# Graph network: GRU message passing, GCN, masked attention, hyperbolic layer

A Trainium2 kernel in raw Bass, and a series of changes to it. Each change is traced through the code, then its result is given.

The kernel takes 4096 nodes through a GRU layer, a GCN layer, masked attention and a hyperbolic layer, in eight chunks of 512 nodes. Every engine has its own instruction stream, and only semaphores order the streams; `Steps` turns a chunk and a step name into the count c times the number of names plus the position. An attention pass walks 16 columns of eight units: TensorE makes scores 11 heads ahead, VectorE masks 10 ahead, ScalarE exponentiates 6 ahead, and Pool builds mask biases `BIAS_LEAD` columns ahead. The same pass finishes the previous chunk through `post_steps`, which run at the end of slot (n, u) on VectorE and ScalarE and at entry 2n + half on Pool. The sync queue loads masks, queries and residuals, held back by counts such as `bias_ready` and `scores_ready`.

## The inputs

The reference program's inputs, by name, type and shape:

~~~text
x: float32 [4096, 128]
adj: float32 [4096, 4096]
L0_gnn_W_msg: float32 [128, 128]
L0_gnn_b_msg: float32 [128]
L0_gnn_W_ih: float32 [384, 128]
L0_gnn_W_hh: float32 [384, 128]
L0_gnn_b_ih: float32 [384]
L0_gnn_b_hh: float32 [384]
L1_gnn_weight: float32 [128, 128]
L1_gnn_bias: float32 [128]
L2_gnn_Wq: float32 [128, 128]
L2_gnn_bq: float32 [128]
L2_gnn_Wk: float32 [128, 128]
L2_gnn_bk: float32 [128]
L2_gnn_Wv: float32 [128, 128]
L2_gnn_bv: float32 [128]
L2_gnn_Ws: float32 [128, 128]
L2_gnn_bs: float32 [128]
L2_gnn_Wb: float32 [384, 1]
L3_gnn_weight: float32 [128, 128]
L3_gnn_bias: float32 [128]
~~~

## The kernel

This version passes the check below. Parts that the changes do not touch are left out, as marked.

~~~python
from contextlib import ExitStack
import concourse.bass as bass
from concourse import mybir
F32 = mybir.dt.float32
F32R = mybir.dt.float32r
BF16 = mybir.dt.bfloat16
ALU = mybir.AluOpType
ACT = mybir.ActivationFunctionType
AX = mybir.AxisListType
P = 128
N = 4096
CONSTS = 6
WEIGHTS = 19
TILES = N // P
CHUNK = 512
CHUNKS = N // CHUNK
TPC = CHUNK // P
SLOTS = 8
JPS = TILES // SLOTS
H, C = 4, 32
BLOCK = 1024
BLOCKS = N // BLOCK
COLS = TPC * BLOCKS
UPB = BLOCK // P
SCORE_SCALE = 1.0 / float(C) ** 0.5
MASKED = -1.0e30
LOWEST = -1.0e20
LN_EPS = 1e-5
MIN_NORM = 1e-15
MAX_NORM = 1.0 - 0.004
ARTANH_MAX = 1.0 - 1e-7
VECTOR_UNITS = (0, 2, 4, 6)
SCORE_LEAD = 11
MASK_LEAD = 10
EXP_LEAD = 6
BIAS_LEAD = 6
USE_LAG = 3
OUT_AT = 5
X3_AT = (6, 5)
MX_AT = (7, 5)
def is_zero(c):
    return isinstance(c, int) and c == 0
def head_ahead(c, n, u, lead, last_chunk):
    i = n * H + u // 2 + lead
    if i < COLS * H:
        return c, i // H, i % H
    return None if last_chunk else (c + 1, i // H - COLS, i % H)
class Steps:
    def __init__(self, *names):
        self.names = names
    def __call__(self, c, name):
        return c * len(self.names) + self.names.index(name) + 1
class TurnBanks:
    BANKS = (4, 5, 6)
# ... lines 55 to 67 left out
    def bank(self, use):
        return self.BANKS[self.uses.index(use) % len(self.BANKS)]
# ... lines 70 to 81 left out
TURN_BANKS = TurnBanks()
UNITS = [(n, u) for n in range(COLS) for u in range(UPB)]
BY_VECTOR = [n * UPB + u for n, u in UNITS if u in VECTOR_UNITS]
BY_SCALAR = [n * UPB + u for n, u in UNITS if u not in VECTOR_UNITS]
def build_program(nc, adj_cols, adj, x_tiles, x_t, w_msg, b_msg, w_ih, w_hh, b_ih, b_hh, w_gcn, b_gcn,
                  w_q, b_q, w_k, b_k, w_vs, b_vs, w_beta, w_hyp, b_hyp, out):
    x1_dram = nc.dram_tensor("x1_dram", [P, TILES * P], F32)
    x2_dram = nc.dram_tensor("x2_dram", [P, TILES * P], F32)
    root_dram = nc.dram_tensor("root_dram", [P, TILES * P], F32)
    x3_dram = nc.dram_tensor("x3_dram", [P, TILES * P], F32)
    q4_dram = nc.dram_tensor("q4_dram", [CHUNKS, 4, H, C, CHUNK], F32)
    k4_dram = nc.dram_tensor("k4_dram", [CHUNKS, 4, H, C, CHUNK], F32)
    with ExitStack() as ctx:
        def sb(name, shape, dt=F32):
            return ctx.enter_context(nc.sbuf_tensor(name, shape, dt))
        def sem(name):
            return ctx.enter_context(nc.semaphore(name))
# ... lines 99 to 113 left out
        def cut(n):
            taken[0] += n
            return small[:, taken[0] - n:taken[0]]
# ... lines 117 to 137 left out
        RING = SLOTS * JPS * CHUNK
# ... lines 139 to 159 left out
        bank = ctx.enter_context(nc.psum_tensor("bank", [P, 8, CHUNK], F32))
        def tiles(ap):
            return ap.rearrange("p (t f) -> p t f", f=P)
        def per_tile(row, n=TPC):
            return row.unsqueeze(1).to_broadcast([P, n, P])
# ... lines 165 to 176 left out
        GP = Steps("degree", "msg", "r", "z", "n_in", "n_hid", "y_turned", "x1_turned", "support")
        GA = Steps("agg", "msg", "r", "z", "n", "x1_t")
        GV = Steps("degree", "deg_on", "hn", "rhn", "npre", "diff", "zdiff", "nz", "y", "bn6", "bn", "x1", "dinv", "scaled")
        GG = Steps("deg_max", "deg_pow", "eps", "rstd")
# ... lines 181 to 183 left out
        CP = Steps("turned", "x2_turned", "k", "q", "vs")
        CA = Steps("agg", "x2_t", "k_hi", "q_hi")
        CV = Steps("self", "dinv", "y", "bn6", "bn", "x2", "k_lo", "q_lo", "v", "root")
        CG = Steps("x1_bias", "eps", "rstd")
# ... lines 188 to 198 left out
        tile_pe, tile_act, tile_dve, tile_pool = [sem(f"tile_{e}") for e in ("pe", "act", "dve", "pool")]
        TP = Steps("turned")
        TA = Steps("weights", "copied")
        TV = Steps("rowmax", "below", "wide", "out")
        TG = Steps("wsum", "pair", "rowsum", "noedge", "guard", "recip", "mix")
        att_pe, att_act, att_dve, att_pool = [sem(f"att_{e}") for e in ("pe", "act", "dve", "pool")]
        att_in, att_x3_out = sem("att_in"), sem("att_x3_out")
        AP_ = Steps("x3_turned", "mx")
        AA = Steps("ez", "x3_t", "mx", "ln_a", "ln_b", "tanh", "ln_c", "ln_d")
        AV = Steps("zz", "one_ez", "beta", "bn6", "bn", "x3", "xx", "mm", "mh", "hh")
        AG = Steps("zo", "zr", "z", "diff", "sum", "root_b", "y", "eps", "rstd", "x3sq", "mxsq", "mxhb",
# ... lines 210 to 215 left out
        HP = Steps("turned")
        HA = Steps("agg", "uu", "tanh", "ln_a", "ln_b", "w", "ww", "tanh2")
        HV = Steps("y", "bn6", "bn", "out")
        HG = Steps("un", "un_max", "p", "un_inv", "fac", "wn", "wn_max", "p2", "wn_inv", "f2", "fh", "eps", "rstd")
        block = ctx.enter_context(nc.Block())
        @block.sync
        def _(sp):
# ... lines 223 to 239 left out
            def load_mask(c, m, fresh):
                t, b = m // BLOCKS, m % BLOCKS
                if not (fresh and m < 2):
                    sp.wait_ge(bias_ready, c * COLS + m - 1)
                sp.dma_start(adj_in[:, m % 2, :],
                             adj[bass.ds((c * TPC + t) * P, P), b * BLOCK:(b + 1) * BLOCK]
                             ).then_inc(adj_landed[m % 2], 16)
            def load_queries(c, t, fresh):
                if not (fresh and t < 2):
                    sp.wait_ge(scores_ready, (c * TPC + t - 1) * BLOCKS * H)
                for g in range(4):
                    sp.dma_start(parts[g * C:(g + 1) * C, t % 2, :].bitcast(F32).rearrange("p (h n) -> p h n", h=H),
                                 q4_dram[bass.ds(c, 1), g, :, :, t * P:(t + 1) * P].rearrange("o h c n -> (o c) h n")
                                 ).then_inc(q4_landed[t % 2], 16)
            def attention_loads(c, first):
                for m in range(COLS):
                    if m % BLOCKS == 0:
                        load_queries(c, m // BLOCKS, first)
                    load_mask(c, m, first)
                    if m == 8 and not first:
                        load_residuals(c - 1)
                    if m == 15 and not first:
                        store_x3(c - 1)
            def load_residuals(c):
                if not is_zero(c):
                    sp.wait_ge(att_pool, AG(c - 1, "xt"))
                    sp.wait_ge(att_x3_out, 16 * c)
                sp.dma_start(x2_g, x2_dram[:, bass.ds(c * CHUNK, CHUNK)]).then_inc(att_in, 16)
                sp.dma_start(root_g, root_dram[:, bass.ds(c * CHUNK, CHUNK)]).then_inc(att_in, 16)
            def store_x3(c):
                sp.wait_ge(att_dve, AV(c, "x3"))
                sp.dma_start(x3_dram[:, bass.ds(c * CHUNK, CHUNK)], x3_g).then_inc(att_x3_out, 16)
            sp.wait_ge(ring_multiplied, 2 * CHUNKS * SLOTS)
            sp.wait_ge(gcn_dve, CV(CHUNKS - 1, "root"))
# ... lines 274 to 295 left out
        def _(pe):
            def turn4(dst_bank, src):
                for t in range(4):
                    last = pe.transpose(bank[:, dst_bank, t * P:(t + 1) * P], src[:, t * P:(t + 1) * P], ident[:, :])
                return last
            def product(layer, c, hooks):
                stat = stat_x if layer == 0 else stat_s
                for s in range(SLOTS):
                    pe.wait_ge(ring_landed[s], 16 * (layer * CHUNKS + c + 1))
                    for j in range(JPS):
                        jt = s * JPS + j
                        mm_ = pe.matmul(bank[:, 0, :], stat[:, jt, :], ring[:, s, j, :], start=(jt == 0),
                                        stop=(jt == TILES - 1))
                    mm_.then_inc(ring_multiplied, 1)
                    for hook in hooks.get(s, ()):
                        hook()
            def degree(c):
                pe.wait_ge(ring_summed, (c + 1) * SLOTS)
                for t in range(TPC):
                    for half_ in range(2):
                        last = pe.matmul(bank[:, 7, t:t + 1], colsum[:, half_ * CHUNK + t * P:half_ * CHUNK + (t + 1) * P],
                                         ones, start=(half_ == 0), stop=(half_ == 1))
                last.then_inc(gru_pe, 1)
            def message(c):
                pe.wait_ge(gru_act, GA(c, "agg"))
                pe.matmul(bank[:, 2, :], wmsg, agg_t, start=True, stop=True).then_inc(gru_pe, 1)
            def gates(c):
                pe.wait_ge(gru_act, GA(c, "msg"))
                pe.wait_ge(gru_xt_in, 16 * (c + 1))
                for g in range(2):
                    pe.matmul(bank[:, 3 + g, :], wih[:, g * P:(g + 1) * P], msg_t, start=True, stop=False)
                    pe.matmul(bank[:, 3 + g, :], whh[:, g * P:(g + 1) * P], xt_in, start=False,
                              stop=True).then_inc(gru_pe, 1)
                pe.matmul(bank[:, 5, :], wih[:, 2 * P:3 * P], msg_t, start=True, stop=True).then_inc(gru_pe, 1)
                pe.matmul(bank[:, 6, :], whh[:, 2 * P:3 * P], xt_in, start=True, stop=True).then_inc(gru_pe, 1)
            def turn_y(c):
                pe.wait_ge(gru_dve, GV(c, "y"))
                turn4(7, y_t).then_inc(gru_pe, 1)
            def turn_x1(c):
                pe.wait_ge(gru_dve, GV(c, "x1"))
                turn4(7, x_new).then_inc(gru_pe, 1)
            def support(c):
                pe.wait_ge(gru_act, GA(c, "x1_t"))
                for t in range(TPC):
                    last = pe.matmul(bank[:, 1, t * P:(t + 1) * P], x_new_t[:, t * P:(t + 1) * P], wgcn[:, :],
                                     start=True, stop=True)
                last.then_inc(gru_pe, 1)
            def gru_hooks(c, support_at=SLOTS - 1):
                return {0: [lambda: degree(c), lambda: message(c)], 1: [lambda: gates(c)], 3: [lambda: turn_y(c)],
                        5: [lambda: turn_x1(c)], support_at: [lambda: support(c)]}
            def turn_agg(c):
                pe.wait_ge(gcn_act, CA(c, "agg"))
                turn4(1, agg_t).then_inc(gcn_pe, 1)
            def turn_x2(c):
                pe.wait_ge(gcn_dve, CV(c, "x2"))
                turn4(1, x_new).then_inc(gcn_pe, 1)
            def project(c):
                pe.wait_ge(gcn_act, CA(c, "x2_t"))
                pe.matmul(bank[:, 3, :], wk[:, :], x_new_t, start=True, stop=True).then_inc(gcn_pe, 1)
                pe.matmul(bank[:, 4, :], wq[:, :], x_new_t, start=True, stop=True).then_inc(gcn_pe, 1)
                for t in range(TPC):
                    last = pe.matmul(bank[:, 5 + t // 2, (t % 2) * 256:(t % 2) * 256 + 256],
                                     x_new_t[:, t * P:(t + 1) * P], wvs[:, :], start=True, stop=True)
                last.then_inc(gcn_pe, 1)
            def gcn_hooks(c):
                return {0: [lambda: turn_agg(c)], 4: [lambda: turn_x2(c)], 5: [lambda: project(c)]}
            def run(hooks):
                for s in sorted(hooks):
                    for hook in hooks[s]:
                        hook()
# ... lines 366 to 372 left out
            pe.wait_ge(gru_act, GA(CHUNKS - 1, "agg"))
            pe.wait_ge(gru_dve, GV(CHUNKS - 2, "scaled"))
            hooks = gru_hooks(CHUNKS - 1, support_at=6)
            hooks[6] = hooks[6] + [lambda: pe.wait_ge(gru_dve, GV(CHUNKS - 1, "scaled"))]
            product(1, 0, hooks)
            with pe.Fori(1, CHUNKS) as c:
# ... lines 379 to 407 left out
            def turn_unit(c, n, u, first):
                if u == 0:
                    pe.wait_ge(exp_ready, (c * COLS + n) * H + H)
                turn_bank(c, first, ("unit", n, u))
                b_ = TURN_BANKS.bank(("unit", n, u))
                for h in range(H):
                    last = pe.transpose(bank[:, b_, h * P:(h + 1) * P], cols[:, n % 4, h, u * P:(u + 1) * P],
                                        ident[:, :])
                last.then_inc(unit_turned, 1)
# ... lines 417 to 430 left out
            def turn_out(c, t, body_c, first, use):
                pe.wait_ge(tile_act, TA(c * TPC + t, "copied"))
                turn_bank(body_c, first, use)
                turn4(TURN_BANKS.bank(use), o_t).then_inc(tile_pe, 1)
            def turn_x3(c, dst, body_c=None):
                pe.wait_ge(att_dve, AV(c, "x3"))
                if body_c is not None:
                    turn_bank(body_c, False, ("x3",))
                turn4(dst, x3_g).then_inc(att_pe, 1)
            def mobius_product(c, dst, body_c=None):
                pe.wait_ge(att_act, AA(c, "x3_t"))
                if body_c is not None:
                    turn_bank(body_c, False, ("mx",))
                for t in range(TPC):
                    last = pe.matmul(bank[:, dst, t * P:(t + 1) * P], x3_t[:, t * P:(t + 1) * P], whyp[:, :],
                                     start=True, stop=True)
                last.then_inc(att_pe, 1)
            def attention(c, first, last_chunk):
                for n in range(COLS):
                    for u in range(UPB):
                        ahead = head_ahead(c, n, u, SCORE_LEAD, last_chunk)
                        if u % 2 == 0 and ahead:
                            scores(*ahead, False)
                        turn_unit(c, n, u, first)
                        k = n * UPB + u
                        if k >= USE_LAG:
                            attend(c, k - USE_LAG, first)
                        if u == OUT_AT and n % BLOCKS == 0:
                            if n > 0:
                                turn_out(c, n // BLOCKS - 1, c, first, ("out", n))
                            elif not first:
                                turn_out(c - 1, TPC - 1, c, first, ("out", 0))
                        if (n, u) == X3_AT and not first:
                            turn_x3(c - 1, TURN_BANKS.bank(("x3",)), c)
                        if (n, u) == MX_AT and not first:
                            mobius_product(c - 1, TURN_BANKS.bank(("mx",)), c)
                for k in range(COLS * UPB - USE_LAG, COLS * UPB):
                    attend(c, k, first)
# ... lines 469 to 476 left out
            def turn_u(c):
                pe.wait_ge(hyp_act, HA(c, "agg"))
                turn4(1, agg_t).then_inc(hyp_pe, 1)
            last = CHUNKS - 1
            pe.wait_ge(att_pool, AG(last - 1, "xt"))
            def final_out():
                pe.wait_ge(tile_act, TA(last * TPC + TPC - 1, "copied"))
                turn4(1, o_t).then_inc(tile_pe, 1)
            product(2, 0, {0: [final_out], 2: [lambda: turn_x3(last, 2)], 3: [lambda: mobius_product(last, 3)],
                           6: [lambda: pe.wait_ge(att_pool, AG(last, "xt"))]})
            with pe.Fori(1, CHUNKS) as c:
                pe.wait_ge(hyp_act, HA(c - 1, "agg"))
# ... lines 489 to 491 left out
        def _(act):
# ... lines 493 to 505 left out
            def gru(c, first):
                if not first:
                    act.wait_ge(gru_dve, GV(c - 1, "y"))
                    act.wait_ge(gru_x1_out, 16 * c)
                act.dma_start(xt_in, x_t[:, bass.ds(c * CHUNK, CHUNK)]).then_inc(gru_xt_in, 16)
# ... lines 511 to 517 left out
                act.activation(z_t, bank[:, 4, :], ACT.Tanh, bias=brz[:, 1:2], scale=0.5).then_inc(gru_act, 1)
                act.wait_ge(gru_dve, GV(c, "npre"))
                act.activation(n_t, hn_t, ACT.Tanh, bias=bih[:, 2:3]).then_inc(gru_act, 1)
                act.wait_ge(gru_dve, GV(c, "x1"))
                act.dma_start(x1_dram[:, bass.ds(c * CHUNK, CHUNK)], x_new).then_inc(gru_x1_out, 16)
                act.wait_ge(gru_pe, GP(c, "x1_turned"))
# ... lines 524 to 561 left out
            def exponent(c, m, h):
                t, b = m // BLOCKS, m % BLOCKS
                if h == 0:
                    act.wait_ge(shift_ready, c * COLS + m + 1)
                piece = cols[:, m % 4, h, :]
                i = b * H + h
                act.activation(piece, piece, ACT.Exp, bias=shift[:, t % 2, i:i + 1], scale=SCORE_SCALE,
                               accum_out=blocksum[:, t % 2, i:i + 1]).then_inc(exp_ready, 1)
            def copy_unit(c, n, u, first):
                k = n * UPB + u
                act.wait_ge(unit_turned, c * COLS * UPB + k + 1)
                if not (first and k < 4):
                    act.wait_ge(unit_used, c * COLS * UPB + k - 3)
                act.activation(turned[:, k % 4, :], bank[:, TURN_BANKS.bank(("unit", n, u)), :],
                               ACT.Copy).then_inc(unit_copied_act, 1)
            def block_weights(c, t):
                g = c * TPC + t
                act.wait_ge(tile_dve, TV(g, "below"))
                act.activation(mix, mix, ACT.Exp, scale=SCORE_SCALE).then_inc(tile_act, 1)
            def copy_out(c, t):
                g = c * TPC + t
                act.wait_ge(unit_used, (g + 1) * BLOCKS * UPB)
                if not is_zero(g):
                    act.wait_ge(tile_pe, TP(g - 1, "turned"))
                act.activation(o_t, bank[:, 7, :], ACT.Copy).then_inc(tile_act, 1)
            def post_steps(c, x3_bank, mx_bank, wide_free):
                def beta_exp():
                    act.wait_ge(att_dve, AV(c, "zz"))
                    act.activation(ez, zz, ACT.Exp, scale=-1.0).then_inc(att_act, 1)
                def copy_x3():
                    act.wait_ge(att_pe, AP_(c, "x3_turned"))
                    act.wait_ge(tile_dve, TV(wide_free, "out"))
                    act.activation(x3_t, bank[:, x3_bank, :], ACT.Copy).then_inc(att_act, 1)
                def copy_mx():
                    act.wait_ge(att_pe, AP_(c, "mx"))
                    act.activation(mx_g, bank[:, mx_bank, :], ACT.Copy).then_inc(att_act, 1)
                def logs(name):
                    act.wait_ge(att_pool, AG(c, name))
                    act.activation(t1, s3, ACT.Ln, bias=1.0, scale=1.0).then_inc(att_act, 1)
                    act.activation(t2, s3, ACT.Ln, bias=1.0, scale=-1.0).then_inc(att_act, 1)
                def arg_tanh():
                    act.wait_ge(att_pool, AG(c, "arg2"))
                    act.activation(s4, s4, ACT.Tanh).then_inc(att_act, 1)
                return {(3, 3): beta_exp, (6, 6): copy_x3, (7, 6): copy_mx, (9, 7): lambda: logs("xn_min"),
                        (10, 7): arg_tanh, (14, 7): lambda: logs("pn")}
            def attention(c, first, last_chunk):
                post = {} if first else post_steps(c - 1, TURN_BANKS.bank(("x3",)), TURN_BANKS.bank(("mx",)), c * TPC)
                for n in range(COLS):
                    for u in range(UPB):
                        if n % BLOCKS == BLOCKS - 1 and u == 4:
                            block_weights(c, n // BLOCKS)
                        if n % BLOCKS == 0 and u == 2:
                            if n > 0:
                                copy_out(c, n // BLOCKS - 1)
                            elif not first:
                                copy_out(c - 1, TPC - 1)
                        if u not in VECTOR_UNITS:
                            copy_unit(c, n, u, first)
                        ahead = head_ahead(c, n, u, EXP_LEAD, last_chunk)
                        if u % 2 == 1 and ahead:
                            exponent(*ahead)
                        if (n, u) in post:
                            post[(n, u)]()
# ... lines 625 to 671 left out
        def _(dve):
            def row_stats(src, sem_):
                for t in range(TPC):
                    last = dve.bn_stats(bn6[:, 6 * t:6 * t + 6], src[:, t * P:(t + 1) * P])
                last.then_inc(sem_, 1)
            def mean_and_var(sem_, st, c):
                dve.wait_ge(sem_, st(c, "bn6"))
                dve.nop(nofuse=True)
                for t in range(TPC):
                    last = dve.bn_aggr(mean_var[:, t, :], bn6[:, 6 * t:6 * t + 6])
                last.then_inc(sem_, 1)
            def norm_stats(src, sem_, st, c):
                row_stats(src, sem_)
                mean_and_var(sem_, st, c)
            def normalise(dst, src):
                for t in range(TPC):
                    last = dve.tensor_scalar(dst[:, t * P:(t + 1) * P], src[:, t * P:(t + 1) * P],
                                             mean_var[:, t, 0:1], rstd[:, t:t + 1], ALU.subtract, ALU.mult)
                return last
# ... lines 691 to 694 left out
            dve.wait_ge(bias_dve, 3)
            dve.tensor_scalar(brz, brz, 0.5, None, ALU.mult).then_inc(bias_dve, 1)
            dve.wait_ge(bias_pool, 3)
            dve.wait_ge(bias_act, 2)
            dve.tensor_scalar(hb[:, 2:3], hb[:, 2:3], MAX_NORM, hb[:, 0:1], ALU.min, ALU.mult).then_inc(bias_dve, 1)
            dve.wait_ge(bias_dve, 5)
            dve.tensor_scalar(hbias[:, :], hbias[:, :], hb[:, 2:3], None, ALU.mult).then_inc(bias_dve, 1)
            def sum_slot(c, s, fresh):
                dve.wait_ge(ring_landed[s], 16 * (c + 1))
                lo = ring[:, s, 0:2, :].rearrange("p j i -> p (j i)")
                hi = ring[:, s, 2:4, :].rearrange("p j i -> p (j i)")
                if s == 0:
                    if not fresh:
                        dve.wait_ge(gru_pe, GP(c - 1, "degree"))
                    dve.tensor_tensor(colsum, lo, hi, ALU.add).then_inc(ring_summed, 1)
                else:
                    dve.wait_ge(ring_summed, c * SLOTS + s)
                    dve.tensor_tensor(colsum, colsum, lo, ALU.add).then_inc(half_summed, 1)
                    dve.wait_ge(half_summed, c * (SLOTS - 1) + s)
                    dve.tensor_tensor(colsum, colsum, hi, ALU.add).then_inc(ring_summed, 1)
            def gru_steps(c):
                def degree():
                    dve.wait_ge(gru_pe, GP(c, "degree"))
                    dve.tensor_scalar(deg, bank[:, 7, 0:4], 1.0, None, ALU.add).then_inc(gru_dve, 1)
                    dve.wait_ge(gru_dve, GV(c, "degree"))
                    dve.tensor_scalar(deg_on, deg, 0.0, None, ALU.is_gt).then_inc(gru_dve, 1)
                def gate():
                    dve.wait_ge(gru_pe, GP(c, "n_hid"))
                    dve.tensor_scalar(hn_t, bank[:, 6, :], bhh[:, 2:3], 0.5, ALU.add, ALU.mult).then_inc(gru_dve, 1)
                    dve.wait_ge(gru_dve, GV(c, "hn"))
                    dve.wait_ge(gru_act, GA(c, "r"))
                    dve.scalar_tensor_tensor(hn_t, r_t, 1.0, hn_t, ALU.add, ALU.mult).then_inc(gru_dve, 1)
                    dve.wait_ge(gru_dve, GV(c, "rhn"))
                    dve.tensor_tensor(hn_t, bank[:, 5, :], hn_t, ALU.add).then_inc(gru_dve, 1)
                def blend():
                    dve.wait_ge(gru_act, GA(c, "n"))
                    dve.tensor_tensor(y_t, xt_in, n_t, ALU.subtract).then_inc(gru_dve, 1)
                    dve.wait_ge(gru_dve, GV(c, "diff"))
                    dve.scalar_tensor_tensor(y_t, z_t, 1.0, y_t, ALU.add, ALU.mult).then_inc(gru_dve, 1)
                    dve.wait_ge(gru_dve, GV(c, "zdiff"))
                    dve.scalar_tensor_tensor(y_t, y_t, 0.5, n_t, ALU.mult, ALU.add).then_inc(gru_dve, 1)
                    dve.wait_ge(gru_dve, GV(c, "nz"))
                    dve.tensor_tensor(y_t, y_t, xt_in, ALU.add).then_inc(gru_dve, 1)
                def stats():
                    dve.wait_ge(gru_pe, GP(c, "y_turned"))
                    norm_stats(bank[:, 7, :], gru_dve, GV, c)
                def norm():
                    dve.wait_ge(gru_pool, GG(c, "rstd"))
                    normalise(x_new, bank[:, 7, :]).then_inc(gru_dve, 1)
                def scale():
                    dve.wait_ge(gru_pool, GG(c, "deg_pow"))
                    dcol = dinv[:, bass.ds(c * TPC, TPC)]
                    dve.tensor_tensor(dcol, deg, deg_on, ALU.mult).then_inc(gru_dve, 1)
                    dve.wait_ge(gru_dve, GV(c, "dinv"))
                    dve.wait_ge(gru_pe, GP(c, "support"))
                    dve.tensor_tensor(stat_s[:, bass.ds(c * TPC, TPC), :], tiles(bank[:, 1, :]),
                                      dcol.unsqueeze(2).to_broadcast([P, TPC, P]), ALU.mult).then_inc(gru_dve, 1)
                return {0: [degree], 2: [gate, blend], 4: [stats], 5: [norm], 7: [scale]}
            def sums(c, fresh, steps):
                for s in range(SLOTS):
                    sum_slot(c, s, fresh)
                    for step in steps.get(s, ()):
                        step()
# ... lines 758 to 764 left out
            def gcn(c):
                dve.wait_ge(gcn_pe, CP(c, "turned"))
                dve.tensor_tensor(tiles(y_n), tiles(bank[:, 1, :]), stat_s[:, bass.ds(c * TPC, TPC), :],
                                  ALU.add).then_inc(gcn_dve, 1)
                dve.tensor_copy(deg, dinv[:, bass.ds(c * TPC, TPC)]).then_inc(gcn_dve, 1)
                dve.wait_ge(gcn_dve, CV(c, "dinv"))
                dve.wait_ge(gcn_pool, CG(c, "x1_bias"))
# ... lines 772 to 798 left out
            def mask(c, m, h, first):
# ... lines 800 to 811 left out
                if h == H - 1:
                    dve.wait_ge(masked_ready, (c * COLS + m) * H + H)
                    dve.tensor_scalar(shift[:, t % 2, b * H:(b + 1) * H], blockmax[:, t % 2, b * H:(b + 1) * H],
                                      -SCORE_SCALE, None, ALU.mult).then_inc(shift_ready, 1)
            def copy_unit(c, n, u, first):
                k = n * UPB + u
                dve.wait_ge(unit_turned, c * COLS * UPB + k + 1)
                if not (first and k < 4):
                    dve.wait_ge(unit_used, c * COLS * UPB + k - 3)
                dve.tensor_copy(turned[:, k % 4, :], bank[:, TURN_BANKS.bank(("unit", n, u)), :]).then_inc(unit_copied_dve, 1)
# ... lines 822 to 829 left out
            def weigh(c, t, b_):
                g = c * TPC + t
                dve.wait_ge(tile_pool, TG(g, "mix"))
                dve.wait_ge(tile_pe, TP(g, "turned"))
                dve.tensor_tensor(wide.rearrange("p (k f) -> p k f", f=C), bank[:, b_, :].rearrange("p (k f) -> p k f", f=C),
                                  mix.unsqueeze(2).to_broadcast([P, BLOCKS * H, C]), ALU.mult).then_inc(tile_dve, 1)
            def add_blocks(c, t):
                g = c * TPC + t
                dve.wait_ge(tile_dve, TV(g, "wide"))
                dve.tensor_reduce(o_n[:, t * P:(t + 1) * P].rearrange("p (f h) -> p h f", h=H),
                                  wide.rearrange("p (b h f) -> p h f b", b=BLOCKS, h=H), AX.X,
                                  ALU.add).then_inc(tile_dve, 1)
            def post_steps(c):
                def beta_logit():
                    dve.wait_ge(att_pool, AG(c, "z"))
                    dve.tensor_reduce(zz, tiles(y_g), AX.X, ALU.add).then_inc(att_dve, 1)
                def gate():
                    dve.wait_ge(att_act, AA(c, "ez"))
                    dve.tensor_scalar(ez, ez, 1.0, None, ALU.add).then_inc(att_dve, 1)
                    dve.wait_ge(att_dve, AV(c, "one_ez"))
                    dve.reciprocal(beta, ez).then_inc(att_dve, 1)
                def stats():
                    dve.wait_ge(att_pool, AG(c, "y"))
                    row_stats(y_g, att_dve)
                def norm():
                    dve.wait_ge(att_pool, AG(c, "rstd"))
                    normalise(x3_g, y_g).then_inc(att_dve, 1)
                def norm_x3():
                    dve.wait_ge(att_pool, AG(c, "x3sq"))
                    dve.tensor_reduce(xx, tiles(y_g), AX.X, ALU.add).then_inc(att_dve, 1)
                def norm_mx():
                    dve.wait_ge(att_pool, AG(c, "mxsq"))
                    dve.tensor_reduce(mm, tiles(y_g), AX.X, ALU.add).then_inc(att_dve, 1)
                def bias_mx():
                    dve.wait_ge(att_pool, AG(c, "mxhb"))
                    dve.tensor_reduce(mh, tiles(root_g), AX.X, ALU.add).then_inc(att_dve, 1)
                def norm_h():
                    dve.wait_ge(att_pool, AG(c, "hsq"))
                    dve.tensor_reduce(hh, tiles(y_g), AX.X, ALU.add).then_inc(att_dve, 1)
                return {(2, 5): beta_logit, (3, 5): gate, (4, 7): stats,
                        (5, 1): lambda: mean_and_var(att_dve, AV, c), (6, 3): norm, (7, 3): norm_x3,
                        (8, 5): norm_mx, (9, 1): bias_mx, (13, 5): norm_h}
            def attention(c, first, last_chunk):
                post = post_steps(c - 1) if not first else {}
                for n in range(COLS):
                    for u in range(UPB):
                        ahead = head_ahead(c, n, u, MASK_LEAD, last_chunk)
                        if u % 2 == 0 and ahead:
                            mask(*ahead, first and n < COLS - BLOCKS)
                        if u in VECTOR_UNITS:
                            copy_unit(c, n, u, first)
                        if n % BLOCKS == 0 and not (first and n == 0):
                            done = (c, n // BLOCKS - 1) if n > 0 else (c - 1, TPC - 1)
                            if u == 6:
                                weigh(*done, TURN_BANKS.bank(("out", n)))
                        if n % BLOCKS == 1 and u == 1 and not (first and n == 1):
                            done = (c, n // BLOCKS - 1) if n > 1 else (c - 1, TPC - 1)
                            add_blocks(*done)
                        if n % BLOCKS == BLOCKS - 1 and u == 1:
                            below_max(c, n // BLOCKS)
                        if (n, u) in post:
                            post[(n, u)]()
# ... lines 892 to 917 left out
        def _(pool):
# ... lines 919 to 928 left out
            pool.wait_ge(bias_pool, 1)
            pool.tensor_scalar(hb[:, 1:2], hb[:, 1:2], MIN_NORM, None, ALU.max).then_inc(bias_pool, 1)
            pool.wait_ge(bias_pool, 2)
            pool.tensor_tensor(hb[:, 0:1], hb[:, 1:2], minus_one[:, 0:1], ALU.pow).then_inc(bias_pool, 1)
            def stage(sem_, st):
                def step(c, name, ins):
                    ins.then_inc(sem_, 1)
                    pool.wait_ge(sem_, st(c, name))
                    pool.nop(nofuse=True)
                return step
            def rsqrt_var(c, step):
                pool.nop(nofuse=True)
                step(c, "eps", pool.tensor_scalar(rstd, mean_var[:, :, 1], LN_EPS, None, ALU.add))
                step(c, "rstd", pool.tensor_tensor(rstd, rstd, minus_half, ALU.pow))
            def gru(c):
                step = stage(gru_pool, GG)
                pool.wait_ge(gru_dve, GV(c, "deg_on"))
                pool.nop(nofuse=True)
                step(c, "deg_max", pool.tensor_scalar(deg, deg, 1e-30, None, ALU.max))
                step(c, "deg_pow", pool.tensor_tensor(deg, deg, minus_half, ALU.pow))
                pool.wait_ge(gru_dve, GV(c, "bn"))
                rsqrt_var(c, step)
            gru(0)
# ... lines 952 to 967 left out
            def mask_bias(c, m, first):
                pool.wait_ge(adj_landed[m % 2], 16 * (c * COLS // 2 + m // 2 + 1))
                if not (first and m < 4):
                    pool.wait_ge(masked_ready, (c * COLS + m - 3) * H)
                pool.nop(nofuse=True)
                pool.tensor_scalar(maskbias[m % 4], adj_in[:, m % 2, :], 0.0, MASKED, ALU.is_equal,
                                   ALU.mult).then_inc(bias_ready, 1)
            def post_steps(c):
                step = stage(att_pool, AG)
                def tt(name, out_, a, b, op):
                    step(c, name, pool.tensor_tensor(out_, a, b, op))
                def ts(name, out_, a, x, op, y=None, op2=None):
                    if op2 is None:
                        step(c, name, pool.tensor_scalar(out_, a, x, None, op))
                    else:
                        step(c, name, pool.tensor_scalar(out_, a, x, y, op, op2))
                def beta_terms():
                    pool.wait_ge(tile_dve, TV(c * TPC + TPC - 1, "out"))
                    pool.wait_ge(att_in, 32 * (c + 1))
                    tt("zo", tiles(y_g), tiles(o_n), per_tile(wbo[:, :]), ALU.mult)
                    tt("zr", tiles(mx_g), tiles(root_g), per_tile(wbr[:, :]), ALU.mult)
                    tt("z", y_g, y_g, mx_g, ALU.add)
                def residual_terms():
                    tt("diff", root_g, root_g, o_n, ALU.subtract)
                    tt("sum", x2_g, x2_g, o_n, ALU.add)
                def blend():
                    pool.wait_ge(att_dve, AV(c, "beta"))
                    tt("root_b", tiles(root_g), tiles(root_g), beta.unsqueeze(2).to_broadcast([P, TPC, P]), ALU.mult)
                    tt("y", y_g, root_g, x2_g, ALU.add)
                def rs():
                    pool.wait_ge(att_dve, AV(c, "bn"))
                    rsqrt_var(c, step)
                def x3sq():
                    pool.wait_ge(att_dve, AV(c, "x3"))
                    tt("x3sq", y_g, x3_g, x3_g, ALU.mult)
                def mx_terms():
                    pool.wait_ge(att_act, AA(c, "mx"))
                    pool.wait_ge(att_dve, AV(c, "xx"))
                    tt("mxsq", y_g, mx_g, mx_g, ALU.mult)
                    tt("mxhb", tiles(root_g), tiles(mx_g), per_tile(hbias[:, :]), ALU.mult)
                def norms():
                    pool.wait_ge(att_dve, AV(c, "mh"))
                    tt("xn", s1, xx, half, ALU.pow)
                    ts("xn_max", s1, s1, MIN_NORM, ALU.max)
                    tt("mn", s2, mm, half, ALU.pow)
                    ts("mn_max", s2, s2, MIN_NORM, ALU.max)
                    ts("xn_min", s3, s1, ARTANH_MAX, ALU.min)
                def argument():
                    pool.wait_ge(att_act, AA(c, "ln_b"))
                    tt("a", t1, t1, t2, ALU.subtract)
                    ts("a_half", t1, t1, 0.5, ALU.mult)
                    tt("xn_inv", s4, s1, minus_one, ALU.pow)
                    tt("arg", s4, s4, s2, ALU.mult)
                    tt("arg2", s4, s4, t1, ALU.mult)
                def coefficients():
                    pool.wait_ge(att_act, AA(c, "tanh"))
                    pool.nop(nofuse=True)
# ... lines 1025 to 1039 left out
                    tt("B", s7, s7, s3, ALU.mult)
                def mobius_sum():
                    tt("bias_b", tiles(root_g), per_tile(hbias[:, :]), s7.unsqueeze(2).to_broadcast([P, TPC, P]),
                       ALU.mult)
                    tt("mx_a", tiles(mx_g), tiles(mx_g), s6.unsqueeze(2).to_broadcast([P, TPC, P]), ALU.mult)
                    tt("h", mx_g, mx_g, root_g, ALU.add)
                    tt("hsq", y_g, mx_g, mx_g, ALU.mult)
                def norms_h():
                    pool.wait_ge(att_dve, AV(c, "hh"))
                    tt("hn", s1, hh, half, ALU.pow)
                    ts("hn_max", s1, s1, MIN_NORM, ALU.max)
                    ts("pn", s3, s1, MAX_NORM, ALU.min)
                def factor():
                    pool.wait_ge(att_act, AA(c, "ln_d"))
                    tt("fa", t1, t1, t2, ALU.subtract)
                    ts("fa_half", t1, t1, 0.5, ALU.mult)
                    tt("hn_inv", s1, s1, minus_one, ALU.pow)
                    tt("fac", s1, s1, t1, ALU.mult)
                    tt("xt", stat_s[:, bass.ds(c * TPC, TPC), :], tiles(mx_g), s1.unsqueeze(2).to_broadcast([P, TPC, P]),
                       ALU.mult)
                return {3: beta_terms, 5: residual_terms, 8: blend, 10: rs, 13: x3sq, 16: mx_terms, 18: norms,
                        20: argument, 22: coefficients, 24: mobius_sum, 28: norms_h, 31: factor}
            def block_mix(c, t):
                g = c * TPC + t
                step = stage(tile_pool, TG)
                pool.wait_ge(tile_act, TA(g, "weights"))
                pool.wait_ge(exp_ready, (g + 1) * BLOCKS * H)
                step(g, "wsum", pool.tensor_tensor(mix2, mix, blocksum[:, t % 2, :], ALU.mult))
                step(g, "pair", pool.tensor_tensor(mix2[:, 0:2 * H], mix2[:, 0:2 * H], mix2[:, 2 * H:4 * H], ALU.add))
                step(g, "rowsum", pool.tensor_tensor(rowsum, mix2[:, 0:H], mix2[:, H:2 * H], ALU.add))
                step(g, "noedge", pool.tensor_scalar(noedge, rowsum, 0.0, None, ALU.is_equal))
                step(g, "guard", pool.tensor_tensor(rowsum, rowsum, noedge, ALU.add))
                step(g, "recip", pool.tensor_tensor(rrow, rowsum, minus_one, ALU.pow))
                step(g, "mix", pool.tensor_tensor(mix.rearrange("p (b h) -> p b h", h=H),
                                                  mix.rearrange("p (b h) -> p b h", h=H),
                                                  rrow.unsqueeze(1).to_broadcast([P, BLOCKS, H]), ALU.mult))
            pool.wait_ge(bias_dve, 6)
            pool.wait_ge(bias_act, 3)
            def attention(c, first, last_chunk):
                post = post_steps(c - 1) if not first else {}
                for n in range(COLS):
                    for half_ in range(2):
                        if half_ == 1:
                            ahead = n + BIAS_LEAD
                            if ahead < COLS:
                                mask_bias(c, ahead, first)
                            elif not last_chunk:
                                mask_bias(c + 1, ahead - COLS, False)
                        if half_ == 1 and n % BLOCKS == BLOCKS - 1:
                            block_mix(c, n // BLOCKS)
                        if 2 * n + half_ in post:
                            post[2 * n + half_]()
# ... lines 1092 to 1100 left out
            def hyperbolic(c):
# ... lines 1102 to 1112 left out
                pool.nop(nofuse=True)
                pool.tensor_scalar(t2, t2, 0.5, None, ALU.mult).then_inc(hyp_sub, 1)
                pool.wait_ge(hyp_sub, 2 * c + 2)
                step(c, "fac", pool.tensor_tensor(s5, s5, t2, ALU.mult))
# ... lines 1117 to 1132 left out
def kernel(x, adj, L0_gnn_W_msg, L0_gnn_b_msg, L0_gnn_W_ih, L0_gnn_W_hh, L0_gnn_b_ih, L0_gnn_b_hh,
# ... lines 1134 to 1138 left out
    def a(v):
        return np.asarray(v)
# ... lines 1141 to 1159 left out
    args = {name: nc.dram_tensor(name, v.shape, F32, kind="ExternalInput").ap() for name, v in arrays.items()}
    out = nc.dram_tensor("out", (P, TILES * P), F32, kind="ExternalOutput").ap()
# ... lines 1162 to 1165 left out
~~~

## The check

Each version is built for the chip and then run in the instruction-level simulator with its race detector on. The run must end, and the outputs must be finite and agree with the reference within bounds. A version can fail by a data race (a PSUM bank conflict among them), a semaphore race, a deadlock, NaN or inf, wrong values, a read of memory that it has not written, or a refusal by the build. The simulator fills memory that was never written with NaN and refuses most reads of bytes that still belong to an earlier tile.

## Change 1, to the kernel above

~~~diff
--- before.py
+++ after.py
@@ -336,6 +336,7 @@
                 turn4(7, x_new).then_inc(gru_pe, 1)
             def support(c):
                 pe.wait_ge(gru_act, GA(c, "x1_t"))
+                pe.wait_ge(gru_dve, GV(c, "degree"))
                 for t in range(TPC):
                     last = pe.matmul(bank[:, 1, t * P:(t + 1) * P], x_new_t[:, t * P:(t + 1) * P], wgcn[:, :],
                                      start=True, stop=True)
@@ -602,8 +603,8 @@
                 def arg_tanh():
                     act.wait_ge(att_pool, AG(c, "arg2"))
                     act.activation(s4, s4, ACT.Tanh).then_inc(att_act, 1)
-                return {(3, 3): beta_exp, (6, 6): copy_x3, (7, 6): copy_mx, (9, 7): lambda: logs("xn_min"),
-                        (10, 7): arg_tanh, (14, 7): lambda: logs("pn")}
+                return {(3, 3): beta_exp, (6, 6): copy_x3, (7, 6): copy_mx, (10, 7): lambda: logs("xn_min"),
+                        (11, 7): arg_tanh, (15, 5): lambda: logs("pn")}
             def attention(c, first, last_chunk):
                 post = {} if first else post_steps(c - 1, TURN_BANKS.bank(("x3",)), TURN_BANKS.bank(("mx",)), c * TPC)
                 for n in range(COLS):
~~~

The change adds a wait on `gru_dve` for "degree" to `support`, and moves ScalarE's `logs("xn_min")`, `arg_tanh` and `logs("pn")` to later slots. Two things are to be checked: whether the `gru_dve` count that `support` awaits is reached without `support`, and whether ScalarE can reach each new slot while Pool waits on `att_act` in `argument`, `coefficients` and `factor`.

`GV(c, "degree")` is 14c + 1, and VectorE's `degree` posts it after `GP(c, "degree")`, which TensorE's `degree(c)` raises at hook 0. `support` stands at hook 7, or 6 in the last call. `turn_x1` at hook 5 has already waited on the same engine for `GV(c, "x1")`, 14c + 12, so the added wait is met when it is reached.

At `argument`, entry 20, Pool has posted "xn_min" at 18 and issued biases through column 15. ScalarE's exponent at (10, 7) is head 40 + 3 + 6 = 49, column 12, whose shift VectorE makes at (10, 2); VectorE's last post step before that, (9, 1), takes "mxhb" from entry 16. `coefficients`, entry 22, follows "arg2", and (11, 7) needs shift 13, made at (11, 2).

At entry 31 `block_mix` takes "weights" from (15, 4), and `factor` takes "ln_d" from (15, 5). Any exponent there is the next chunk's column 1, shifted at (15, 2), and "pn" was posted at 28. The six ScalarE entries keep their order, so each `att_act` count keeps its meaning.

Verdict: it passes the check.

Result: the version passed the check.

## Change 2, to the kernel above

~~~diff
--- before.py
+++ after.py
@@ -850,7 +850,7 @@
                     dve.reciprocal(beta, ez).then_inc(att_dve, 1)
                 def stats():
                     dve.wait_ge(att_pool, AG(c, "y"))
-                    row_stats(y_g, att_dve)
+                    norm_stats(y_g, att_dve, AV, c)
                 def norm():
                     dve.wait_ge(att_pool, AG(c, "rstd"))
                     normalise(x3_g, y_g).then_inc(att_dve, 1)
~~~

The change makes `stats` in VectorE's attention `post_steps` call `norm_stats` in place of `row_stats`, and leaves the `mean_and_var` entry at (5, 1) as it was. Two things are to be checked: whether `att_dve` rises per chunk by exactly the number of names in `AV`, and whether every write of `mean_var` is ordered against its reads in `rsqrt_var` and `normalise`.

`norm_stats` calls `row_stats`, which posts one increment, and `mean_and_var`, which posts another. With the entry at (5, 1) kept, `mean_and_var` runs twice, so `att_dve` rises by 11 per chunk against ten names in `AV`. With the second call the count has reached 10c + 6, the number of "x3", before `normalise` has written `x3_g`. That is a fault, but its increment rides on the last of four `bn_aggr` instructions, and the first of them already breaks a rule.

The first call, at (4, 7), posts "bn". Pool's `rs` waits for that, and `rsqrt_var` then reads `mean_var[:, :, 1]` to form `rstd`. At (5, 1) VectorE waits for `AV(c, "bn6")`, a count of its own that is long passed, and writes `mean_var[:, 0, :]`.

The `att_pool` count that VectorE took in `stats` is "y", which Pool posts before `rs`. It says nothing of the later read, so write and read race. The second aggregation computes the same values again from the same `bn6`, but its write still has no order with the read; the extra count is a separate fault.

Verdict: it fails with a data race.

Result: the version failed with a data race.

~~~text
RaceCondition: Single-core race (core 0)
WRITE(small) without proper synchronization with prior op READ(small) which is Pool instruction #172, but this WRITE is only synchronized with Pool instructions through #170.
Prior Instruction I-10640 :  PL TensorScalarPtr out=[dt.float32@small_set+96:[[340, 128], [1, 4]]] in=[dt.float32@small_set+89:[[340, 128], [2, 4]], 0.00001] op0=AluOpType.add reverse0=False op1=AluOpType.bypass reverse1=False apply_transpose=False is_tensor_scalar_addr=False is_scalar_tensor_tensor=False is_tensor_tensor_scan=False negate_second_output=False  update:S[att_pool]++1
Current Instruction I-8903 : DVE BNStatsAggregate out=[dt.float32@small_set+88:[[340, 128], [1, 2]]] in=[dt.float32@small_set+64:[[340, 128], [1, 6]]] 
~~~

## Change 3, to the kernel above

~~~diff
--- before.py
+++ after.py
@@ -850,7 +850,7 @@
                     dve.reciprocal(beta, ez).then_inc(att_dve, 1)
                 def stats():
                     dve.wait_ge(att_pool, AG(c, "y"))
-                    row_stats(y_g, att_dve)
+                    norm_stats(y_g, att_dve, AV, c)
                 def norm():
                     dve.wait_ge(att_pool, AG(c, "rstd"))
                     normalise(x3_g, y_g).then_inc(att_dve, 1)
@@ -866,9 +866,8 @@
                 def norm_h():
                     dve.wait_ge(att_pool, AG(c, "hsq"))
                     dve.tensor_reduce(hh, tiles(y_g), AX.X, ALU.add).then_inc(att_dve, 1)
-                return {(2, 5): beta_logit, (3, 5): gate, (4, 7): stats,
-                        (5, 1): lambda: mean_and_var(att_dve, AV, c), (6, 3): norm, (7, 3): norm_x3,
-                        (8, 5): norm_mx, (9, 1): bias_mx, (13, 5): norm_h}
+                return {(2, 3): beta_logit, (3, 5): gate, (5, 1): stats, (6, 3): norm, (8, 1): norm_x3,
+                        (9, 5): norm_mx, (10, 1): bias_mx, (14, 3): norm_h}
             def attention(c, first, last_chunk):
                 post = post_steps(c - 1) if not first else {}
                 for n in range(COLS):
@@ -1057,8 +1056,8 @@
                     tt("fac", s1, s1, t1, ALU.mult)
                     tt("xt", stat_s[:, bass.ds(c * TPC, TPC), :], tiles(mx_g), s1.unsqueeze(2).to_broadcast([P, TPC, P]),
                        ALU.mult)
-                return {3: beta_terms, 5: residual_terms, 8: blend, 10: rs, 13: x3sq, 16: mx_terms, 18: norms,
-                        20: argument, 22: coefficients, 24: mobius_sum, 28: norms_h, 31: factor}
+                return {2: beta_terms, 3: residual_terms, 8: blend, 11: rs, 14: x3sq, 17: mx_terms, 21: norms,
+                        22: argument, 24: coefficients, 25: mobius_sum, 29: norms_h, 31: factor}
             def block_mix(c, t):
                 g = c * TPC + t
                 step = stage(tile_pool, TG)
~~~

The change merges `mean_and_var` into `stats` at (5, 1) and retimes most VectorE and Pool `post_steps` entries. Two things are to be checked: whether `bias_ready` lets `load_residuals` issue while Pool waits on `att_in` in `beta_terms` at entry 2, and whether `norms` at entry 21 gets its `masked_ready` and `att_dve` counts while ScalarE waits at (9, 7) in `logs("xn_min")`.

At entry 2 of the pass over chunk c, Pool stands at column 1, half 0, and its last bias is column 0 + 6, so `bias_ready` is 16c + 7. `load_mask(c, 8)` waits for 16c + 8 - 1, the same number. `load_queries(c, 2)` ahead of it needs the scores of columns 0 to 3, the last issued by TensorE at (1, 0). `load_residuals` follows with waits on "xt" and `att_x3_out` from the previous pass, so `att_in` gains its 32.

At column 10, half 1, `mask_bias` for the next chunk's column 0 needs `masked_ready` at 4(16c + 13). Its last head, 51, is masked by VectorE at (10, 2); `norms` then needs "mh" from (10, 1). ScalarE, held at (9, 7), has copied unit 79 and exponentiated through head 45. TensorE turns unit 80 once head 43 is done, and `attend` at (9, 7) has released unit 76, so `copy_unit` at (10, 0) passes. "mxhb" came from entry 17.

VectorE thus reaches (10, 2), and "xn_min" frees ScalarE. Entry 29 needs head 67 from (14, 2) and "hh" from (14, 3), both ahead of ScalarE's wait for "pn" at (14, 7). The merged `stats` posts "bn6" and "bn" once each, keeping ten counts per chunk.

Verdict: it passes the check.

Result: the version passed the check.

## Change 4, to the kernel above

~~~diff
--- before.py
+++ after.py
@@ -603,7 +603,7 @@
                     act.wait_ge(att_pool, AG(c, "arg2"))
                     act.activation(s4, s4, ACT.Tanh).then_inc(att_act, 1)
                 return {(3, 3): beta_exp, (6, 6): copy_x3, (7, 6): copy_mx, (9, 7): lambda: logs("xn_min"),
-                        (10, 7): arg_tanh, (14, 7): lambda: logs("pn")}
+                        (10, 7): arg_tanh, (14, 3): lambda: logs("pn")}
             def attention(c, first, last_chunk):
                 post = {} if first else post_steps(c - 1, TURN_BANKS.bank(("x3",)), TURN_BANKS.bank(("mx",)), c * TPC)
                 for n in range(COLS):
~~~

The change moves ScalarE's `logs("pn")` from slot (14, 7) to slot (14, 3) of the attention loop. Two things are to be checked: whether Pool's `norms_h` can raise `att_pool` to "pn" without any ScalarE work placed after slot (14, 3), and whether the last reads of the earlier `t1` and `t2` are complete before `logs("pn")` overwrites them.

`norms_h` runs at Pool entry 28, column 14, half 0, and waits for "hh". VectorE posts that at (13, 5) after "hsq", which `mobius_sum` posts at entry 24. Its copy at (13, 4), unit 108, needs TensorE's turn of column 13, whose last exponent, head 55, ScalarE issues at (12, 3), and `unit_used` through unit 104. Pool's bias at column 13 needs head 63, masked at (13, 2). `block_mix` at entry 23 needs the weights from (11, 4). ScalarE's part in all of these lies before (14, 3), so "pn" arrives while it stands there.

`argument` reads `t1` and `t2` in "a", then `t1` in "a_half" and "arg2". Each Pool step runs `pool.wait_ge(sem_, st(c, name))` after its instruction, so it completes before the next issues. "pn" comes after `argument`, `coefficients` and `mobius_sum` in Pool's program, so the count that `logs` awaits covers all their reads.

"ln_c" and "ln_d" still follow "tanh" in ScalarE's order, and `factor` at entry 31 waits for "ln_d" before it reads `t1` and `t2`.

Verdict: it passes the check.

Result: the version passed the check.

## Change 5, on top of change 3

~~~diff
--- before.py
+++ after.py
@@ -1056,8 +1056,8 @@
                     tt("fac", s1, s1, t1, ALU.mult)
                     tt("xt", stat_s[:, bass.ds(c * TPC, TPC), :], tiles(mx_g), s1.unsqueeze(2).to_broadcast([P, TPC, P]),
                        ALU.mult)
-                return {2: beta_terms, 3: residual_terms, 8: blend, 11: rs, 14: x3sq, 17: mx_terms, 21: norms,
-                        22: argument, 24: coefficients, 25: mobius_sum, 29: norms_h, 31: factor}
+                return {3: beta_terms, 5: residual_terms, 8: blend, 10: rs, 13: x3sq, 16: mx_terms, 18: norms,
+                        20: argument, 22: coefficients, 24: mobius_sum, 28: norms_h, 31: factor}
             def block_mix(c, t):
                 g = c * TPC + t
                 step = stage(tile_pool, TG)
~~~

The change returns Pool's `post_steps` entries to their original slots, while VectorE keeps its merged `stats` and retimed entries. Two things are to be checked: whether VectorE can reach `bias_mx` at (10, 1) while Pool waits in `norms` at entry 18 and ScalarE at (9, 7), and whether it can reach `norm_h` at (14, 3) while Pool waits in `norms_h` at entry 28.

Entry 18 is column 9, half 0, where Pool has issued biases through column 14. VectorE's mask at (10, 0) is head 50, column 12. `bias_mx` takes "mxhb" from entry 16, which itself needed "mx" from (7, 6) and "xx" from (8, 1). ScalarE, held at (9, 7), has copied unit 79 and exponentiated through head 45. TensorE turns unit 80 once column 10 ends with head 43, issued at (9, 3). VectorE's copy of unit 80 also needs `unit_used` at 128c + 77, that is unit 76, attended at (9, 7). VectorE reaches (10, 1), "mh" releases `norms`, and "xn_min" releases ScalarE.

Entry 28 is column 14, half 0, with biases out to the next chunk's column 3. VectorE's mask at (14, 2) is head 67, the next chunk's column 0. Its copy of unit 114 needs column 14's exponents, whose head 59 issues at (13, 3), and unit 110 attended. `weigh` at (12, 6) takes the mix of entry 23, and `norm_h` takes "hsq" of entry 24. ScalarE's wait for "pn" stands later, at (14, 7), so "hh" is posted.

Verdict: it passes the check.

Result: the version passed the check.
